# A change to a kernel

A Trainium2 kernel in raw Bass. Each change is traced through the code before it is run; then its result is given, and at the end why.

## The inputs

The reference program's inputs, by name, type and shape:

~~~text
x: float32 [16, 512, 128]
adj: int32 [16, 512, 512]
L0_gnn_W: float32 [128, 128]
L0_gnn_a_1: float32 [128, 1]
L0_gnn_a_2: float32 [128, 1]
L0_gnn_a_12: float32 [128, 128]
L0_gnn_W_1: float32 [128, 128]
L0_gnn_W_2: float32 [128, 128]
L0_ffn_gate_w: float32 [128, 16]
L0_ffn_gate_b: float32 [16]
L0_ffn_w1: float32 [16, 128, 256]
L0_ffn_b1: float32 [16, 256]
L0_ffn_w2: float32 [16, 256, 128]
L0_ffn_b2: float32 [16, 128]
L0_ffn_gamma: float32 [128]
L0_ffn_beta: float32 [128]
~~~

## The kernel

This version passes the check below. Parts that the changes do not touch are left out, as marked.

~~~python
from contextlib import ExitStack
import concourse.bass as bass
from concourse import mybir
F32 = mybir.dt.float32
BF16 = mybir.dt.bfloat16
I32 = mybir.dt.int32
U32 = mybir.dt.uint32
ALU = mybir.AluOpType
ACT = mybir.ActivationFunctionType
AX_X = mybir.AxisListType.X
P = 128
ALPHA = 0.2
NEG_INF = -9e15
EPS = 1e-5
FAR = float(1 << 20)
def graph_attention_and_routed_experts(nc, x, adj, W, a_1, a_2, a_12, W_1, W_2, gate_w, gate_b, w1, b1, w2, b2,
                                       gamma, beta, out):
    G, N, D = x.shape
    TPG = N // P
    TILES = G * TPG
    TOK = G * N
    E, _, F = w1.shape
    FC = F // P
    K = 2
    assert D == P and N == 512 and FC == 2 and E == 16
    META = 2
    ROW = D + META
    BIN = TOK + P
    PAD_ROW = E * BIN
    TU = 16
    XS = 8
    XR = TU // XS
    XT = TOK * K // P + E
    XC = 2
    XP = XT // XC
    assert XT % TU == 0
    TURNS = XT // TU
    assert 2 * (TURNS - 1) == G
    YB = 4
    AHEAD = 2
    BEFORE = 2
    bins = nc.dram_tensor("expert_bins", (PAD_ROW + P, ROW), F32, kind="Internal").ap()
    results = nc.dram_tensor("expert_results", (TOK * K, D), F32, kind="Internal").ap()
    with ExitStack() as ctx:
        def sb(name, shape, dt=F32):
            return ctx.enter_context(nc.sbuf_tensor(name, shape, dt))
        def sem(name):
            return ctx.enter_context(nc.semaphore(name))
        bank = [ctx.enter_context(nc.psum_tensor(f"bank{i}", [P, 512], F32)) for i in range(8)]
        ident = sb("ident", [P, P])
        ident_bf = sb("ident_bf", [P, P], BF16)
        ones_bf = sb("ones_bf", [P, P], BF16)
# ... lines 53 to 56 left out
        ones = sb("ones", [P, P])
        half = sb("half", [P, 2 * TPG])
        pad_rows = sb("pad_rows", [P, ROW])
        W_sb = sb("W_sb", [P, D])
# ... lines 61 to 63 left out
        WT = sb("WT", [P, D])
# ... lines 65 to 76 left out
        b2_all = sb("b2_all", [P, E * D])
        gamma_all = sb("gamma_all", [P, D])
        beta_all = sb("beta_all", [P, D])
        x_sb = sb("x_sb", [P, TILES, D])
        token2 = sb("token2", [P, TILES])
        ay4 = sb("ay4", [P, TILES])
        row_min = sb("row_min", [P, TPG])
        row_sum = sb("row_sum", [P, TILES])
        gap = sb("gap", [P, TPG])
        gate_exp = sb("gate_exp", [P, TPG])
        gate_sum = sb("gate_sum", [P, TPG])
        with ExitStack() as graph_only:
            adj_sb = graph_only.enter_context(nc.sbuf_tensor("adj_sb", [P, TPG, N], I32))
            no_edge = graph_only.enter_context(nc.sbuf_tensor("no_edge", [P, TPG, N], BF16))
            relu4 = graph_only.enter_context(nc.sbuf_tensor("relu4", [P, 2, N], F32))
            prob = graph_only.enter_context(nc.sbuf_tensor("prob", [P, TPG, N], F32))
        yy = sb("yy", [P, YB, TPG, K * D])
        outn = sb("outn", [P, YB, TPG, D])
        feat = sb("feat", [P, TPG, D])
        featT = sb("featT", [P, 2, N])
        qT = sb("qT", [P, 2, N])
        vh = sb("vh", [P, 2, TPG, 2 * D])
        probT = sb("probT", [P, 2, N])
        z = sb("z", [P, TPG, D])
        zneg = sb("zneg", [P, TPG, D])
        rinv = sb("rinv", [P, TPG])
        bn = sb("bn", [P, 2 * TPG, 6])
        mv = sb("mv", [P, 2 * TPG, 2])
        var_eps = sb("var_eps", [P, 2 * TPG])
        rstd = sb("rstd", [P, 2 * TPG])
        row = sb("row", [P, TPG, D])
        row_out = sb("row_out", [P, 2, K, TPG, ROW])
# ... lines 109 to 123 left out
        PADC = 8
        scan = [sb(f"scan{i}", [P, PADC + E]) for i in range(2)]
        passed = sb("passed", [P, XC, E])
        passed_ends = sb("passed_ends", [P, XC, E])
        col = sb("col", [P, 4, XC])
        diag = sb("diag", [P, 2, XT])
        first_row_i = sb("first_row_i", [P, XT], I32)
        expert_i = sb("expert_i", [P, BEFORE + XT + AHEAD], I32)
        xg = sb("xg", [P, XS, ROW])
        xgT = sb("xgT", [P, 2, P])
        w1_cur = sb("w1_cur", [P, 4, F])
        hidT = sb("hidT", [P, 4, F])
        y = sb("y", [P, XS, D])
        dest = sb("dest", [P, XS], U32)
        shift = sb("shift", [P, 2 * TPG])
        s_early, s_gnn_w, s_late, s_const = sem("early_loaded"), sem("gnn_weights_loaded"), sem("late_loaded"), sem("constants_made")
        s_wt, s_wt_sb = sem("setup_matmul_done"), sem("setup_copied")
        s_x, s_adj = sem("x_loaded"), sem("adj_loaded")
        s_mask = sem("mask_made")
        s_bn, s_bn1, s_bn2 = sem("first_stats_made"), sem("feat_stats_made"), sem("row_stats_made")
        s_mv1, s_mv2 = sem("feat_variances_made"), sem("row_variances_made")
        s_rs1, s_rs2 = sem("feat_rstd_made"), sem("row_rstd_made")
        s_row_out, s_row_kept, s_slots = sem("row_out_copied"), sem("row_kept"), sem("slot_steps")
        s_pow = [sem("feat_rstd_step"), sem("row_rstd_step")]
        s_feat, s_x2n = sem("feat_made"), sem("rows_made")
        s_ft, s_ft_sb = sem("featT_done"), sem("featT_copied")
        s_qt, s_qt_sb = sem("qT_done"), sem("qT_copied")
# ... lines 151 to 158 left out
        s_member, s_rank, s_slot = sem("member_made"), sem("rank_done"), sem("slots_made")
        s_bin = [sem(f"rows_in_bins_{b}") for b in range(2)]
        s_tab, s_tab_done, s_pad = sem("table_steps"), sem("table_made"), sem("padding_written")
        s_diag, s_spread = sem("table_diagonals_made"), sem("table_spread")
        s_padrow = sem("pad_tile_written")
        s_xg = [sem(f"tokens_loaded_{u}") for u in range(XS)]
        s_tx, s_xgt = sem("xgT_done"), sem("xgT_copied")
        s_wc, s_mm1, s_hr = sem("w1_copied"), sem("hidden_done"), sem("hidden_relu_made")
        s_mm2, s_y = sem("expert_out_done"), sem("expert_out_made")
        s_sc = [sem(f"results_scattered_{u}") for u in range(XS)]
        s_gap, s_gexp, s_biased = sem("gap_made"), sem("gate_exp_made"), sem("bias_added")
        s_yy = [sem(f"results_loaded_{u}") for u in range(YB)]
        s_sum, s_fs, s_beta = sem("tokens_summed"), sem("final_stats"), sem("beta_added")
        s_shift = sem("final_shift_made")
        s_fg, s_fmv, s_frs, s_fn, s_fo = sem("gamma_used"), sem("final_var"), sem("final_rstd"), sem("final_normed"), sem("final_made")
        s_out = sem("out_stored")
        s_settled = {name: sem(f"waited_{name}") for name in ("Pool", "DVE")}
        def wait_for(eng, s, value):
            if not isinstance(value, int) or value > 0:
                eng.wait_ge(s, value)
        def settle(eng):
            eng.sem_inc(s_settled[eng.engine.name], 1)
        def tiles_of(array, k):
            return array[:, k * TPG:(k + 1) * TPG] if isinstance(k, int) else array[:, bass.ds(k * TPG, TPG)]
        def xg_of(k):
            return x_sb[:, k * TPG:(k + 1) * TPG, :] if isinstance(k, int) else x_sb[:, bass.ds(k * TPG, TPG), :]
        res_v = results.rearrange("(g i p k) d -> g p i (k d)", g=G, p=P, k=K)
        def load_results(eng, g, b):
            src = res_v[g] if isinstance(g, int) else res_v[bass.ds(g, 1)].rearrange("a p i d -> p (a i) d")
            eng.dma_start(yy[:, b, :, :], src).then_inc(s_yy[b], 16)
        def last_turns(eng, body):
            for g in range(YB):
                body(g, g)
            with eng.Fori(1, G // YB - 1) as h:
                for b in range(YB):
                    body(h * YB + b, b)
            for g in range(G - YB, G + YB):
                body(g, g % YB)
        def tile_at(array, k, i):
            t = k * TPG + i
            return array[:, bass.ds(t, 1)] if not isinstance(t, int) else array[:, t:t + 1]
        class Steps:
            def __init__(self, eng, s, turn, each, done=0):
                self.eng, self.s, self.turn, self.each, self.n = eng, s, turn, each, done
            def did(self, ins):
                ins.then_inc(self.s, 1)
                self.n += 1
            def wait(self):
                self.eng.wait_ge(self.s, self.turn * self.each + self.n)
            def end(self):
                assert self.n == self.each, (self.n, self.each)
        def turns(eng, body):
            for k in range(-2, 4):
                body(k, k % 2, k // 2)
            with eng.Fori(2, G // 2 - 1) as h:
                for b in range(2):
                    body(h * 2 + b, b, h)
            for k in range(G - 2, G + 3):
                body(k, k % 2, k // 2)
        def has(k, back):
            return not isinstance(k, int) or 0 <= k - back < G
        named = [0]
        def int_registers(eng, table, at, n, high):
            named[0] += 1
            regs = [eng.alloc_register(f"{table.name}_{named[0]}_{i}") for i in range(n)]
            eng.reg_load(regs, table[0:1, bass.ds(at, n)] if not isinstance(at, int) else table[0:1, at:at + n])
            out = [nc.s_assert_within(eng.snap(r), 0, high, skip_runtime_bounds_check_because="made from counts")
                   for r in regs]
            return out, regs
        def free_registers(eng, regs):
            for r in regs:
                eng.free_register(r)
        GATE_STEPS, SLOT_STEPS = 4, 3
        def bin_wait(eng, b, n):
            if not isinstance(n, int) or n > 0:
                eng.wait_ge(s_bin[b], 16 * K * TPG * n)
        block = ctx.enter_context(nc.Block())
        @block.sync
        def _(sp):
            x_v = x.rearrange("g (i p) d -> g p i d", p=P)
            adj_v = adj.rearrange("g (i p) j -> g p i j", p=P)
            sp.dma_start(x_sb[:, 0:TPG, :], x_v[0]).then_inc(s_x, 16)
            sp.dma_start(adj_sb[:, :, :], adj_v[0]).then_inc(s_adj, 16)
            for g in range(1, 3):
                sp.wait_ge(s_x, 16 * g)
                sp.dma_start(x_sb[:, g * TPG:(g + 1) * TPG, :], x_v[g]).then_inc(s_x, 16)
            def load_adj(g):
                sp.wait_ge(s_mask, g)
                src = adj_v[g] if isinstance(g, int) else adj_v[bass.ds(g, 1)].rearrange("a p i j -> p (a i) j")
                sp.dma_start(adj_sb[:, :, :], src).then_inc(s_adj, 16)
            with sp.Fori(1, G - 2) as g:
                load_adj(g)
                sp.wait_ge(s_x, 16 * g + 32)
                sp.dma_start(x_sb[:, bass.ds((g + 2) * TPG, TPG), :],
                             x_v[bass.ds(g + 2, 1)].rearrange("a p i d -> p (a i) d")).then_inc(s_x, 16)
            for g in range(G - 2, G):
                load_adj(g)
            sp.wait_ge(s_const, 1)
            sp.dma_start(bins[PAD_ROW:PAD_ROW + P, :], pad_rows[:, :]).then_inc(s_padrow, 16)
            sp.wait_ge(s_padrow, 16)
            sp.wait_ge(s_tab, 1)
            for e0 in range(0, E, 8):
                at, regs = int_registers(sp, base_i, e0, 8, PAD_ROW)
                for e in range(8):
                    sp.dma_start(bins[bass.ds(at[e], P), :], pad_rows[:, :]).then_inc(s_pad, 16)
                free_registers(sp, regs)
            sp.wait_ge(s_pad, 16 * E)
            sp.wait_ge(s_tab_done, 1)
            for b in range(2):
                bin_wait(sp, b, G // 2)
            def loads(k):
                at, regs = int_registers(sp, first_row_i, k * TU, TU, PAD_ROW)
                for u in range(TU):
                    t = k * TU + u
                    wait_for(sp, s_tx, t - XS + 1)
                    wait_for(sp, s_y, t - XS + 1)
                    sp.dma_start(xg[:, u % XS, :], bins[bass.ds(at[u], P), :]).then_inc(s_xg[u % XS], 16)
                free_registers(sp, regs)
            loads(0)
            with sp.Fori(1, TURNS) as k:
                loads(k)
            for u in range(XS):
                sp.wait_ge(s_sc[u], 16 * TURNS * XR)
            out_v = out.rearrange("g (i p) d -> g p i d", p=P)
            def store(g):
                sp.wait_ge(s_fo, g + 1)
                dst = out_v[g] if isinstance(g, int) else out_v[bass.ds(g, 1)].rearrange("a p i d -> p (a i) d")
                sp.dma_start(dst, xg_of(g)).then_inc(s_out, 16)
            for g in range(YB):
                load_results(sp, g, g)
            with sp.Fori(0, G) as g:
                store(g)
            sp.wait_ge(s_out, 16 * G)
        @block.gpsimd
        def _(pool):
            nc.gpsimd.memset(ident[:, :], 0.0)
            nc.gpsimd.memset(before_bf[:, :], 1.0)
            nc.gpsimd.memset(ones_bf[:, :], 1.0)
            nc.gpsimd.memset(ones[:, :], 1.0)
            nc.gpsimd.memset(half[:, :], -0.5)
            nc.gpsimd.memset(pad_rows[:, :], 0.0).then_inc(s_early, 1)
            pool.wait_ge(s_early, 1)
            nc.gpsimd.memset(pad_rows[:, D:D + 1], FAR)
            nc.gpsimd.affine_select(ident[:, :], ident[:, :], [[-1, P]], ALU.not_equal, 1.0, base=0,
                                    channel_multiplier=1)
            nc.gpsimd.affine_select(before_bf[:, :], before_bf[:, :], [[1, P]], ALU.is_gt, 0.0, base=0,
                                    channel_multiplier=-1).then_inc(s_early, 1)
            pool.wait_ge(s_early, 2)
            nc.gpsimd.tensor_copy(ident_bf[:, :], ident[:, :])
            nc.gpsimd.iota(expert_no[:, :], [[1, E]], base=0, channel_multiplier=0,
                           allow_small_or_imprecise_dtypes=True)
            nc.gpsimd.iota(bin_start[:, :], [[BIN, E]], base=0, channel_multiplier=0,
# ... lines 311 to 317 left out
            def rstds(o, n, made, done):
                pool.wait_ge(made, n)
                settle(pool)
                nc.gpsimd.tensor_scalar(var_eps[:, o:o + TPG], mv[:, o:o + TPG, 1:2].rearrange("p a b -> p (a b)"), EPS,
                                        None, ALU.add).then_inc(s_pow[o // TPG], 1)
                pool.wait_ge(s_pow[o // TPG], n)
                nc.gpsimd.tensor_tensor(rstd[:, o:o + TPG], var_eps[:, o:o + TPG], half[:, o:o + TPG],
                                        ALU.pow).then_inc(done, 1)
            def scatter_rows(g, b):
                pool.wait_ge(s_slot, g + 1)
                pool.wait_ge(s_row_out, g + 1)
                settle(pool)
                for i in range(TPG):
                    for j in range(K):
                        nc.gpsimd.indirect_dma_start(bins, bass.IndirectOffsetOnAxis(ap=slots[:, b, i, j:j + 1], axis=0),
                                                     row_out[:, b, j, i, :], None).then_inc(s_bin[b], 16)
            def body(k, b, h):
                if has(k, -2):
                    rstds(0, k + 3, s_mv1, s_rs1)
                if has(k, 2):
                    rstds(TPG, k - 1, s_mv2, s_rs2)
                if has(k, 3):
                    scatter_rows(k - 3, 1 - b)
            turns(pool, body)
            def scatter_results(k):
                for u in range(TU):
                    pool.wait_ge(s_y, k * TU + u + 1)
                    settle(pool)
                    nc.gpsimd.indirect_dma_start(results, bass.IndirectOffsetOnAxis(ap=dest[:, u % XS:u % XS + 1], axis=0),
                                                 y[:, u % XS, :], None, bounds_check=TOK * K - 1,
                                                 oob_is_err=False).then_inc(s_sc[u % XS], 16)
            with pool.Fori(0, TURNS) as k:
                scatter_results(k)
            def final_rstd(g, o):
                pool.wait_ge(s_fmv, g + 1)
                wait_for(pool, s_fn, g - 1)
                settle(pool)
                nc.gpsimd.tensor_scalar(var_eps[:, o:o + TPG], mv[:, 0:TPG, 1:2].rearrange("p a b -> p (a b)"), K * K * EPS,
                                        None,
                                        ALU.add).then_inc(s_pow[0], 1)
                pool.wait_ge(s_pow[0], g + G + 1)
                nc.gpsimd.tensor_tensor(rstd[:, o:o + TPG], var_eps[:, o:o + TPG], half[:, 0:TPG], ALU.pow).then_inc(s_frs, 1)
            def last_stage(g, b):
                if has(g, 0):
                    final_rstd(g, b % 2 * TPG)
                if has(g, 2):
                    pool.wait_ge(s_fn, g - 1)
                    nc.gpsimd.tensor_tensor(outn[:, (b - 2) % YB, :, :], outn[:, (b - 2) % YB, :, :],
                                            gamma_all[:, :].rearrange("p (a d) -> p a d", a=1).to_broadcast((P, TPG, D)),
                                            ALU.mult).then_inc(s_fg, 1)
            pool.wait_ge(s_late, 16 * 5)
            last_turns(pool, last_stage)
        @block.scalar
        def _(act):
            def bcast(v, n):
                return v.rearrange("(a n) -> a n", a=1).to_broadcast((P, n))
            for dst, src in ((W_sb[:, :], W), (a12_sb[:, :], a_12), (a1_sb[:, :], a_1), (a2_sb[:, :], a_2),
                             (W21[:, 0:D], W_2), (W21[:, D:2 * D], W_1), (gate_sb[:, :], gate_w),
                             (b1_rows[:, :], b1.rearrange("e (c p) -> (e c) p", p=P)),
                             (gate_bias[:, :], bcast(gate_b, E))):
                act.dma_start(dst, src).then_inc(s_gnn_w, 16)
            act.dma_start(w1_sb[:, :].rearrange("p (e f) -> p e f", e=E), w1.rearrange("e p f -> p e f")).then_inc(s_late, 16)
            act.dma_start(w2_sb[:, :].rearrange("p (a d) -> p a d", d=D),
                          w2.rearrange("e (c p) d -> p (e c) d", p=P)).then_inc(s_late, 16)
            act.dma_start(b2_all[:, :], bcast(b2.rearrange("e d -> (e d)"), E * D)).then_inc(s_late, 16)
            act.dma_start(gamma_all[:, :], bcast(gamma, D)).then_inc(s_late, 16)
            act.dma_start(beta_all[:, :], bcast(beta, D)).then_inc(s_late, 16)
            act.preload_act_table(ACT.Exp)
            def pt_copy(g, i):
                n = g * TPG + i
                act.wait_ge(s_pt, n + 1)
                wait_for(act, s_pv, n - 1)
                nc.scalar.copy(probT[:, 0, :], bank[2][:, :]).then_inc(s_pta, 1)
            def relu(k, i):
                act.wait_ge(s_s, k * TPG + i + 1)
                if i == 0:
                    act.wait_ge(s_ay, k + 1)
                nc.scalar.activation(relu4[:, i % 2, :], bank[i % 2][:, :], ACT.Relu, bias=tile_at(ay4, k, i),
                                     scale=4.0).then_inc(s_relu, 1)
            def exps(k, i):
                act.wait_ge(s_em, k * TPG + i + 1)
                nc.scalar.activation(prob[:, i, :], prob[:, i, :], ACT.Exp, bias=row_min[:, i:i + 1], scale=-1.0,
                                     accum_out=tile_at(row_sum, k, i)).then_inc(s_exp, 1)
            def elu_exp(g):
                act.wait_ge(s_zneg, g + 1)
                nc.scalar.activation(zneg[:, :, :], zneg[:, :, :], ACT.Exp).then_inc(s_e, 1)
            def rows_copy(g):
                act.wait_ge(s_x2t, g + 1)
                nc.scalar.copy(x2T[:, :], bank[7][:, :]).then_inc(s_x2t_sb, 1)
            def products_copy(k, b):
                for pair in range(2):
                    act.wait_ge(s_hv, 2 * k + pair + 1)
                    if pair == 0:
                        wait_for(act, s_z, k - 1)
                    nc.scalar.copy(vh[:, b, 2 * pair:2 * pair + 2, :].rearrange("p a b -> p (a b)"),
                                   bank[4 + pair][:, :]).then_inc(s_hv_sb, 1)
            def features_copy(g, b):
                act.wait_ge(s_ft, g + 1)
                nc.scalar.copy(featT[:, b, :], bank[4][:, :]).then_inc(s_ft_sb, 1)
            def queries_copy(g, b):
                act.wait_ge(s_qt, g + 1)
                nc.scalar.activation(qT[:, b, :], bank[5][:, :], ACT.Identity, bias=u1[:, :]).then_inc(s_qt_sb, 1)
            def rows_out(g, b, before):
                act.wait_ge(s_x2n, g + 1)
                bin_wait(act, b, before)
                nc.scalar.copy(row_out[:, b, 0, :, 0:D], row[:, :, :])
                nc.scalar.copy(row_out[:, b, 1, :, 0:D], row[:, :, :]).then_inc(s_row_out, 1)
            def gate_exps(g):
                act.wait_ge(s_gap, g + 1)
                wait_for(act, s_slot, g)
                nc.scalar.activation(gate_exp[:, :], gap[:, :], ACT.Exp).then_inc(s_gexp, 1)
            def body(k, b, h):
                if has(k, 0):
                    relu(k, 0)
                if has(k, 1):
                    pt_copy(k - 1, 0)
                if has(k, 0):
                    relu(k, 1)
                    exps(k, 0)
                if has(k, 3):
                    rows_copy(k - 3)
                if has(k, 0):
                    products_copy(k, b)
                if has(k, 1):
                    pt_copy(k - 1, 2)
                if has(k, 2):
                    elu_exp(k - 2)
                if has(k, 0):
                    exps(k, 1)
                    relu(k, 2)
                if has(k, -1):
                    features_copy(k + 1, 1 - b)
                if has(k, 3):
                    rows_out(k - 3, 1 - b, h - 2 + b)
                    gate_exps(k - 3)
                if has(k, 0):
                    relu(k, 3)
                    exps(k, 3)
                if has(k, -1):
                    queries_copy(k + 1, 1 - b)
                if has(k, 0):
                    exps(k, 2)
            act.wait_ge(s_wt_sb, 4)
            turns(act, body)
            def x_copy(t, u):
                act.wait_ge(s_tx, t + 1)
                wait_for(act, s_mm1, t - 1)
                nc.scalar.copy(xgT[:, u % 2, :], bank[u % 2][:, 0:P]).then_inc(s_xgt, 1)
            def w1_copy(t, u, e):
                wait_for(act, s_mm1, t - 3)
                nc.scalar.copy(w1_cur[:, u % 4, :], w1_sb[:, bass.ds(e * F, F)]).then_inc(s_wc, 1)
            def ffn(k, first=False, last=False):
                no, regs = int_registers(act, expert_i, k * TU + BEFORE, TU + AHEAD, E - 1)
                if first:
                    w1_copy(0, 0, no[0])
                    w1_copy(1, 1, no[1])
                for u in range(TU):
                    t = k * TU + u
                    if not (last and u + AHEAD >= TU):
                        w1_copy(t + AHEAD, u + AHEAD, no[u + AHEAD])
                    act.wait_ge(s_mm1, t + 1)
                    wait_for(act, s_mm2, t - 3)
                    for c in range(FC):
                        r = nc.scalar.activation(hidT[:, u % 4, c * P:(c + 1) * P], bank[2 + u % 2][:, c * P:(c + 1) * P],
                                                 ACT.Relu, bias=b1_cols[:, bass.ds(no[u] * FC + c, 1)])
                    r.then_inc(s_hr, 1)
                    if not (last and u + 2 >= TU):
                        x_copy(t + 2, u)
                free_registers(act, regs)
            act.wait_ge(s_tab_done, 1)
            act.wait_ge(s_late, 16 * 5)
            x_copy(0, 0)
            x_copy(1, 1)
            ffn(0, first=True)
            with act.Fori(1, TURNS - 1) as k:
                ffn(k)
            ffn(TURNS - 1, last=True)
            def last_stage(g, b):
                if has(g, 1):
                    act.wait_ge(s_shift, g)
                    wait_for(act, s_fo, g - YB)
                    o = (b + 1) % 2 * TPG
                    for i in range(TPG):
                        r = nc.scalar.activation(outn[:, (b - 1) % YB, i, :], yy[:, (b - 1) % YB, i, 0:D],
                                                 ACT.Identity, bias=shift[:, o + i:o + i + 1], scale=rstd[:, o + i:o + i + 1])
                    r.then_inc(s_fn, 1)
                    if not isinstance(g, int) or g - 1 + YB < G:
                        act.wait_ge(s_fn, g)
                        load_results(act, g - 1 + YB, (b - 1) % YB)
            last_turns(act, last_stage)
        @block.tensor
        def _(pe):
            mm = nc.tensor.matmul
            pe.wait_ge(s_const, 1)
            pe.wait_ge(s_gnn_w, 16 * 9)
            nc.tensor.transpose(bank[0][:, 0:P], W_sb[:, :], ident[:, :])
            nc.tensor.transpose(bank[0][:, P:2 * P], a12_sb[:, :], ident[:, :])
            nc.tensor.transpose(bank[0][:, 2 * P:2 * P + E * FC], b1_rows[:, :], ident[0:E * FC, 0:E * FC]).then_inc(s_wt, 1)
            pe.wait_ge(s_wt_sb, 3)
            mm(bank[1][:, 0:D], a12T[:, :], WT[:, :], start=True, stop=True)
            mm(bank[1][:, D:D + 1], WT[:, :], a1_sb[:, :], start=True, stop=True)
            mm(bank[1][:, D + 1:D + 2], WT[:, :], a2_sb[:, :], start=True, stop=True).then_inc(s_wt, 1)
            pe.wait_ge(s_wt_sb, 6)
            mm(bank[2][:, 0:D], WT[:, :], C_sb[:, :], start=True, stop=True).then_inc(s_wt, 1)
            pe.wait_ge(s_wt_sb, 7)
            def prob_transposes(g, i):
                pe.wait_ge(s_exp, g * TPG + i + 1)
                wait_for(pe, s_ptd if i % 2 else s_pta, g * 2 + i // 2)
                for c in range(TPG):
                    last = nc.tensor.transpose(bank[2 + i % 2][:, c * P:(c + 1) * P], prob[:, i, c * P:(c + 1) * P],
                                               ident[:, :])
                last.then_inc(s_pt, 1)
            def scores(k, b, i):
                if i == 0:
                    pe.wait_ge(s_mask, k + 1)
                    pe.wait_ge(s_qt_sb, k + 1)
                wait_for(pe, s_em, k * TPG + i - 1)
                mm(bank[i % 2][:, :], ident_bf[:, :], no_edge[:, i, :], start=True, stop=False)
                mm(bank[i % 2][:, :], qT[:, b, i * P:(i + 1) * P], featT[:, b, :], start=False, stop=True).then_inc(s_s, 1)
            def values(g, b, i):
                if i == 0:
                    wait_for(pe, s_z, g)
                    pe.wait_ge(s_hv_sb, 2 * g + 2)
                pe.wait_ge(s_ptd if i % 2 else s_pta, g * 2 + i // 2 + 1)
                for c in range(TPG):
                    last = mm(bank[6][:, i * P:(i + 1) * P], probT[:, i % 2, c * P:(c + 1) * P], vh[:, b, c, 0:D],
# ... lines 544 to 554 left out
            def features_products(k, b):
                pe.wait_ge(s_ay, k + 1)
                for i in range(TPG):
                    last = mm(bank[4 + i // 2][:, (i % 2) * 2 * D:(i % 2 + 1) * 2 * D],
                              featT[:, b, i * P:(i + 1) * P], W21[:, :], start=True, stop=True)
                    if i % 2:
                        last.then_inc(s_hv, 1)
            def rows_transposes(g):
                pe.wait_ge(s_x2n, g + 1)
                wait_for(pe, s_slot, g)
                for c in range(TPG):
                    last = nc.tensor.transpose(bank[7][:, c * P:(c + 1) * P], row[:, c, :], ident[:, :])
                last.then_inc(s_x2t, 1)
            def logits(g):
                pe.wait_ge(s_x2t_sb, g + 1)
                for c in range(TPG):
                    last = mm(bank[7][:, E * (c + 1):E * (c + 2)], x2T[:, c * P:(c + 1) * P], gate_sb[:, :],
                              start=True, stop=True)
                last.then_inc(s_logit, 1)
            def features_transposes(g):
                pe.wait_ge(s_feat, g + 1)
                wait_for(pe, s_hv_sb, 2 * g - 1)
                for i in range(TPG):
                    last = nc.tensor.transpose(bank[4][:, i * P:(i + 1) * P], feat[:, i, :], ident[:, :])
                last.then_inc(s_ft, 1)
            def queries(g, b):
                pe.wait_ge(s_ft_sb, g + 1)
                wait_for(pe, s_hv_sb, 2 * g)
                mm(bank[5][:, :], M_sb[:, :], featT[:, b, :], start=True, stop=True).then_inc(s_qt, 1)
            def row_logits(g, b):
                pe.wait_ge(s_ft_sb, g + 1)
                for i in range(TPG):
                    last = mm(bank[4][:, i:i + 1], featT[:, b, i * P:(i + 1) * P], u2[:, :], start=True, stop=True)
                last.then_inc(s_small, 1)
            def body(k, b, h):
                if has(k, 1):
                    prob_transposes(k - 1, 0)
                if has(k, 0):
                    scores(k, b, 0)
                if has(k, 1):
                    prob_transposes(k - 1, 1)
                if has(k, 0):
                    scores(k, b, 1)
                if has(k, 3):
                    rows_transposes(k - 3)
                if has(k, 0):
                    features_products(k, b)
                if has(k, 3):
                    logits(k - 3)
                if has(k, 1):
                    prob_transposes(k - 1, 2)
                    prob_transposes(k - 1, 3)
                    values(k - 1, 1 - b, 0)
                if has(k, 0):
                    scores(k, b, 2)
                if has(k, -1):
                    features_transposes(k + 1)
                if has(k, 3):
                    ranks(k - 3)
                if has(k, 0):
                    scores(k, b, 3)
                if has(k, 1):
                    values(k - 1, 1 - b, 1)
                if has(k, -1):
                    queries(k + 1, 1 - b)
                    row_logits(k + 1, 1 - b)
                if has(k, 1):
                    values(k - 1, 1 - b, 2)
                    values(k - 1, 1 - b, 3)
# ... lines 624 to 630 left out
            def x_transpose(t, k, u):
                pe.wait_ge(s_xg[u % XS], 16 * (k * XR + u // XS + 1))
                nc.tensor.transpose(bank[u % 2][:, 0:P], xg[:, u % XS, 0:D], ident[:, :]).then_inc(s_tx, 1)
            def ffn(k, first=False, last=False):
                no, regs = int_registers(pe, expert_i, k * TU, TU + BEFORE, E - 1)
                for u in range(TU):
                    t = k * TU + u
                    pe.wait_ge(s_xgt, t + 1)
                    pe.wait_ge(s_wc, t + 1)
                    wait_for(pe, s_hr, t - 1)
                    for c in range(FC):
                        m1 = mm(bank[2 + u % 2][:, c * P:(c + 1) * P], w1_cur[:, u % 4, c * P:(c + 1) * P],
                                xgT[:, u % 2, :], start=True, stop=True)
                    m1.then_inc(s_mm1, 1)
                    if not (first and u < BEFORE):
                        second(t - BEFORE, (u - BEFORE) % 4, no[u])
                    if not (last and u + 2 >= TU):
                        if u + 2 < TU:
                            x_transpose(t + 2, k, u + 2)
                        else:
                            x_transpose(t + 2, k + 1, u + 2 - TU)
                if last:
                    for u in range(BEFORE):
                        second(TURNS * TU - BEFORE + u, (TU - BEFORE + u) % 4, no[TU + u])
                free_registers(pe, regs)
            def second(t, b, e):
                pe.wait_ge(s_hr, t + 1)
                wait_for(pe, s_biased, t - 1)
                for c in range(FC):
                    m2 = mm(bank[6 + b % 2][:, 0:D], hidT[:, b, c * P:(c + 1) * P],
                            w2_sb[:, bass.ds((e * FC + c) * D, D)], start=(c == 0), stop=(c == FC - 1))
                m2.then_inc(s_mm2, 1)
            x_transpose(0, 0, 0)
            x_transpose(1, 0, 1)
            ffn(0, first=True)
            with pe.Fori(1, TURNS - 1) as k:
                ffn(k)
            ffn(TURNS - 1, last=True)
        @block.vector
        def _(dve):
            V = nc.vector
            setup = Steps(dve, s_wt_sb, 0, 7)
            dve.wait_ge(s_wt, 1)
            setup.did(V.tensor_copy(WT[:, :], bank[0][:, 0:P]))
            setup.did(V.tensor_copy(a12T[:, :], bank[0][:, P:2 * P]))
            setup.did(V.tensor_copy(b1_cols[:, :], bank[0][:, 2 * P:2 * P + E * FC]))
            dve.wait_ge(s_wt, 2)
            setup.did(V.tensor_copy(u1[:, :], bank[1][:, D:D + 1]))
            setup.did(V.tensor_copy(u2[:, :], bank[1][:, D + 1:D + 2]))
            setup.did(V.tensor_copy(C_sb[:, :], bank[1][:, 0:D]))
            dve.wait_ge(s_wt, 3)
            setup.did(V.tensor_copy(M_sb[:, :], bank[2][:, 0:D]))
            def xt(k, i):
                t = k * TPG + i
                return x_sb[:, t, :] if isinstance(t, int) else x_sb[:, bass.ds(t, 1), :].rearrange("p a d -> p (a d)")
            def mask(k):
                dve.wait_ge(s_adj, 16 * (k + 1))
                wait_for(dve, s_s, k * TPG)
                V.tensor_scalar(no_edge[:, :, :], adj_sb[:, :, :], 0.0, NEG_INF, ALU.is_le, ALU.mult).then_inc(s_mask, 1)
            def stats(k, o, s_stats, s_made):
                settle(dve)
# ... lines 692 to 698 left out
                last.then_inc(s_made, 1)
            V.memset(mv[:, :, :], 1.0).then_inc(s_bn, 1)
            dve.wait_ge(s_bn, 1)
            def scores(k, i):
                dve.wait_ge(s_relu, k * TPG + i + 1)
                wait_for(dve, s_pt, (k - 1) * TPG + i + 1)
                settle(dve)
                V.tensor_tensor_reduce(prob[:, i, :], bank[i % 2][:, :], relu4[:, i % 2, :], -ALPHA, 3e38,
                                       ALU.add, ALU.min, row_min[:, i:i + 1]).then_inc(s_em, 1)
            def pt_copy(g, i):
                n = g * TPG + i
                dve.wait_ge(s_pt, n + 1)
                wait_for(dve, s_pv, n - 1)
                V.tensor_copy(probT[:, 1, :], bank[3][:, :]).then_inc(s_ptd, 1)
            def elu_parts(g, b):
# ... lines 714 to 722 left out
                dve.wait_ge(s_z, g + 1)
                V.tensor_scalar(zneg[:, :, :], z[:, :, :], 0.0, None, ALU.min).then_inc(s_zneg, 1)
            def elu_sum(g):
                zs = Steps(dve, s_zs, g, 3, 1)
# ... lines 727 to 749 left out
            def ay_copy(g):
                dve.wait_ge(s_small, g + 1)
                V.tensor_scalar(tiles_of(ay4, g), bank[4][:, 0:TPG], 4.0, None, ALU.mult).then_inc(s_ay, 1)
            def first_stats(g):
                dve.wait_ge(s_x, 16 * (g + 1))
                stats(g, 0, s_bn1, s_mv1)
            def body(k, b, h):
                if has(k, 1):
                    pt_copy(k - 1, 1)
                if has(k, 0):
                    scores(k, 0)
                if has(k, 2):
                    elu_parts(k - 2, b)
                if has(k, 0):
                    scores(k, 1)
                if has(k, -2):
                    first_stats(k + 2)
                if has(k, 3):
                    gate(k - 3)
                if has(k, 2):
                    elu_sum(k - 2)
                    stats(k - 2, TPG, s_bn2, s_mv2)
                if has(k, 0):
                    scores(k, 2)
                    scores(k, 3)
                if has(k, 1):
                    pt_copy(k - 1, 3)
                if has(k, 3):
                    slot(k - 3, 1 - b, h - 2 + b)
                if has(k, -1):
                    mask(k + 1)
                    ay_copy(k + 1)
                if has(k, -2):
                    features(k + 2)
                if has(k, 2):
                    rows(k - 2)
            def gate(g):
# ... lines 787 to 810 left out
                oh = onehot[:, :, :].rearrange("p (a k) e -> p a k e", k=K)
                V.tensor_tensor(member[:, :, :], oh[:, :, 0, :], oh[:, :, 1, :], ALU.add).then_inc(s_member, 1)
                s.end()
            def slot(g, b, before):
# ... lines 815 to 835 left out
                with nc.allow_low_precision(reason="summed in float32; row numbers are whole"):
                    V.tensor_reduce(slots[:, b, :, :].rearrange("p a k -> p (a k)"), picked[:, :, :], AX_X,
                                    ALU.add).then_inc(s_slot, 1)
                s.end()
            dve.wait_ge(s_const, 1)
# ... lines 841 to 882 left out
            tb.did(V.tensor_copy(expert_i[:, BEFORE:BEFORE + XT], bank[0][:, XT:2 * XT]))
            V.tensor_scalar(first_row_i[:, :], bank[0][:, 0:XT], float(PAD_ROW), None, ALU.min).then_inc(s_tab_done, 1)
            dve.wait_ge(s_late, 16 * 5)
            dve.wait_ge(s_tab_done, 1)
            def out_of(t, u, e, tn):
                v = u % XS
                dve.wait_ge(s_mm2, t + 1)
                wait_for(dve, s_sc[v], 16 * (tn * XR + u // XS))
                V.tensor_tensor(y[:, v, :], bank[6 + u % 2][:, 0:D], b2_all[:, bass.ds(e * D, D)], ALU.add).then_inc(s_biased, 1)
                V.tensor_copy(dest[:, v:v + 1], xg[:, v, D:D + 1])
                dve.wait_ge(s_biased, t + 1)
                V.scalar_tensor_tensor(out=y[:, v, :], in0=y[:, v, :], scalar=xg[:, v, D + 1:D + 2], in1=xg[:, v, 0:D],
                                       op0=ALU.mult, op1=ALU.add).then_inc(s_y, 1)
            def add_beta(g):
                V.tensor_tensor(xg_of(g), xg_of(g), beta_all[:, :].rearrange("p (a d) -> p a d", a=1).to_broadcast((P, TPG, D)),
                                ALU.add).then_inc(s_beta, 1)
            def ffn(k, first=False, last=False):
                no, regs = int_registers(dve, expert_i, k * TU, BEFORE + TU, E - 1)
                for u in range(TU):
                    t = k * TU + u
                    if u % XS == XS // 2 and not last:
                        add_beta(k * XR + u // XS)
                    if u >= BEFORE:
                        out_of(t - BEFORE, u - BEFORE, no[u], k)
                    elif not first:
                        out_of(t - BEFORE, TU - BEFORE + u, no[u], k - 1)
                if last:
                    for u in range(BEFORE):
                        out_of(TURNS * TU - BEFORE + u, TU - BEFORE + u, no[TU + u], TURNS - 1)
                free_registers(dve, regs)
            ffn(0, first=True)
            with dve.Fori(1, TURNS - 1) as k:
                ffn(k)
            ffn(TURNS - 1, last=True)
            def last_stage(g, b):
                if has(g, 0):
                    dve.wait_ge(s_yy[b], 16 * (g // YB) + 16 if isinstance(g, int) else (g - b) * (16 // YB) + 16)
                    V.tensor_tensor(yy[:, b, :, 0:D], yy[:, b, :, 0:D], yy[:, b, :, D:2 * D], ALU.add).then_inc(s_sum, 1)
                if has(g, YB):
                    dve.wait_ge(s_fg, g - YB + 1)
                    V.tensor_tensor(xg_of(g - YB), outn[:, b, :, :], xg_of(g - YB), ALU.add).then_inc(s_fo, 1)
                if has(g, 1):
                    o = (b + 1) % 2 * TPG
                    dve.wait_ge(s_frs, g)
                    V.scalar_tensor_tensor(out=shift[:, o:o + TPG], in0=mv[:, 0:TPG, 0:1].rearrange("p a b -> p (a b)"),
                                           scalar=-1.0, in1=rstd[:, o:o + TPG], op0=ALU.mult,
                                           op1=ALU.mult).then_inc(s_shift, 1)
                if has(g, 0):
                    dve.wait_ge(s_sum, g + 1)
                    settle(dve)
                    for i in range(TPG):
                        r = V.bn_stats(bn[:, i, :], yy[:, b, i, 0:D])
                    r.then_inc(s_fs, 1)
                    dve.wait_ge(s_fs, g + 1)
                    settle(dve)
                    for i in range(TPG):
                        r = V.bn_aggr(mv[:, i, :], bn[:, i, :])
                    r.then_inc(s_fmv, 1)
            dve.wait_ge(s_beta, G)
            last_turns(dve, last_stage)
_INS = ["x", "adj", "L0_gnn_W", "L0_gnn_a_1", "L0_gnn_a_2", "L0_gnn_a_12", "L0_gnn_W_1", "L0_gnn_W_2", "L0_ffn_gate_w",
        "L0_ffn_gate_b", "L0_ffn_w1", "L0_ffn_b1", "L0_ffn_w2", "L0_ffn_b2", "L0_ffn_gamma", "L0_ffn_beta"]
def kernel(**inputs):
    import numpy as _np
    import concourse.bacc as _bacc
    from concourse import mybir as _mybir
    from concourse.bass_utils import run_bass_kernel_spmd as _run
    nc = _bacc.Bacc("TRN2", target_bir_lowering=False, num_devices=1)
    arrays, args = {}, []
    for name in _INS:
        a = _np.ascontiguousarray(inputs[name])
        arrays[f"in_{name}_dram"] = a
        args.append(nc.dram_tensor(f"in_{name}_dram", a.shape, _mybir.dt.from_np(a.dtype), kind="ExternalInput").ap())
    out = nc.dram_tensor("out_0_dram", arrays["in_x_dram"].shape, _mybir.dt.float32, kind="ExternalOutput").ap()
    graph_attention_and_routed_experts(nc, *args, out)
    r = _run(nc, [arrays], core_ids=[0])
    return r.results[0]["out_0_dram"]
~~~

## The check

Each version is built for the chip and then run in the instruction-level simulator with its race detector on. The run must end, and the outputs must be finite and agree with the reference within bounds. A version can fail by a data race, a semaphore race, a deadlock, NaN or inf, wrong values, a read of memory that it has not written, or a refusal by the build. The simulator fills memory that was never written with NaN and refuses most reads of bytes that still belong to an earlier tile.

## Change 1, to the kernel above

~~~diff
--- before.py
+++ after.py
@@ -37,6 +37,8 @@
     TURNS = XT // TU
     assert 2 * (TURNS - 1) == G
     YB = 4
+    OB = 4
+    VB = 4
     AHEAD = 2
     BEFORE = 2
     bins = nc.dram_tensor("expert_bins", (PAD_ROW + P, ROW), F32, kind="Internal").ap()
@@ -91,7 +93,7 @@
             relu4 = graph_only.enter_context(nc.sbuf_tensor("relu4", [P, 2, N], F32))
             prob = graph_only.enter_context(nc.sbuf_tensor("prob", [P, TPG, N], F32))
         yy = sb("yy", [P, YB, TPG, K * D])
-        outn = sb("outn", [P, YB, TPG, D])
+        outn = sb("outn", [P, OB, TPG, D])
         feat = sb("feat", [P, TPG, D])
         featT = sb("featT", [P, 2, N])
         qT = sb("qT", [P, 2, N])
@@ -135,7 +137,10 @@
         hidT = sb("hidT", [P, 4, F])
         y = sb("y", [P, XS, D])
         dest = sb("dest", [P, XS], U32)
-        shift = sb("shift", [P, 2 * TPG])
+        final_mv = sb("final_mv", [P, VB, TPG, 2])
+        final_var = sb("final_var", [P, VB, TPG])
+        final_rstd = sb("final_rstd", [P, VB, TPG])
+        shift = sb("shift", [P, VB, TPG])
         s_early, s_gnn_w, s_late, s_const = sem("early_loaded"), sem("gnn_weights_loaded"), sem("late_loaded"), sem("constants_made")
         s_wt, s_wt_sb = sem("setup_matmul_done"), sem("setup_copied")
         s_x, s_adj = sem("x_loaded"), sem("adj_loaded")
@@ -168,6 +173,7 @@
         s_sc = [sem(f"results_scattered_{u}") for u in range(XS)]
         s_gap, s_gexp, s_biased = sem("gap_made"), sem("gate_exp_made"), sem("bias_added")
         s_yy = [sem(f"results_loaded_{u}") for u in range(YB)]
+        s_fvar = sem("final_var_made")
         s_sum, s_fs, s_beta = sem("tokens_summed"), sem("final_stats"), sem("beta_added")
         s_shift = sem("final_shift_made")
         s_fg, s_fmv, s_frs, s_fn, s_fo = sem("gamma_used"), sem("final_var"), sem("final_rstd"), sem("final_normed"), sem("final_made")
@@ -183,17 +189,8 @@
         def xg_of(k):
             return x_sb[:, k * TPG:(k + 1) * TPG, :] if isinstance(k, int) else x_sb[:, bass.ds(k * TPG, TPG), :]
         res_v = results.rearrange("(g i p k) d -> g p i (k d)", g=G, p=P, k=K)
-        def load_results(eng, g, b):
-            src = res_v[g] if isinstance(g, int) else res_v[bass.ds(g, 1)].rearrange("a p i d -> p (a i) d")
-            eng.dma_start(yy[:, b, :, :], src).then_inc(s_yy[b], 16)
-        def last_turns(eng, body):
-            for g in range(YB):
-                body(g, g)
-            with eng.Fori(1, G // YB - 1) as h:
-                for b in range(YB):
-                    body(h * YB + b, b)
-            for g in range(G - YB, G + YB):
-                body(g, g % YB)
+        def load_results(eng, g):
+            eng.dma_start(yy[:, g % YB, :, :], res_v[g]).then_inc(s_yy[g % YB], 16)
         def tile_at(array, k, i):
             t = k * TPG + i
             return array[:, bass.ds(t, 1)] if not isinstance(t, int) else array[:, t:t + 1]
@@ -280,14 +277,18 @@
             for u in range(XS):
                 sp.wait_ge(s_sc[u], 16 * TURNS * XR)
             out_v = out.rearrange("g (i p) d -> g p i d", p=P)
-            def store(g):
+            for g in range(YB):
+                load_results(sp, g)
+            for g in range(G):
+                if g + YB < G:
+                    sp.wait_ge(s_sum, g + 1)
+                    load_results(sp, g + YB)
+                if g >= 3:
+                    sp.wait_ge(s_fo, g - 2)
+                    sp.dma_start(out_v[g - 3], xg_of(g - 3)).then_inc(s_out, 16)
+            for g in range(G - 3, G):
                 sp.wait_ge(s_fo, g + 1)
-                dst = out_v[g] if isinstance(g, int) else out_v[bass.ds(g, 1)].rearrange("a p i d -> p (a i) d")
-                sp.dma_start(dst, xg_of(g)).then_inc(s_out, 16)
-            for g in range(YB):
-                load_results(sp, g, g)
-            with sp.Fori(0, G) as g:
-                store(g)
+                sp.dma_start(out_v[g], xg_of(g)).then_inc(s_out, 16)
             sp.wait_ge(s_out, 16 * G)
         @block.gpsimd
         def _(pool):
@@ -348,25 +349,22 @@
                                                  oob_is_err=False).then_inc(s_sc[u % XS], 16)
             with pool.Fori(0, TURNS) as k:
                 scatter_results(k)
-            def final_rstd(g, o):
-                pool.wait_ge(s_fmv, g + 1)
-                wait_for(pool, s_fn, g - 1)
-                settle(pool)
-                nc.gpsimd.tensor_scalar(var_eps[:, o:o + TPG], mv[:, 0:TPG, 1:2].rearrange("p a b -> p (a b)"), K * K * EPS,
-                                        None,
-                                        ALU.add).then_inc(s_pow[0], 1)
-                pool.wait_ge(s_pow[0], g + G + 1)
-                nc.gpsimd.tensor_tensor(rstd[:, o:o + TPG], var_eps[:, o:o + TPG], half[:, 0:TPG], ALU.pow).then_inc(s_frs, 1)
-            def last_stage(g, b):
-                if has(g, 0):
-                    final_rstd(g, b % 2 * TPG)
-                if has(g, 2):
-                    pool.wait_ge(s_fn, g - 1)
-                    nc.gpsimd.tensor_tensor(outn[:, (b - 2) % YB, :, :], outn[:, (b - 2) % YB, :, :],
-                                            gamma_all[:, :].rearrange("p (a d) -> p a d", a=1).to_broadcast((P, TPG, D)),
-                                            ALU.mult).then_inc(s_fg, 1)
+            def final_power(g):
+                pool.wait_ge(s_fvar, g + 1)
+                nc.gpsimd.tensor_tensor(final_rstd[:, g % VB, :], final_var[:, g % VB, :], half[:, 0:TPG], ALU.pow).then_inc(s_frs, 1)
+            def gamma_product(g):
+                pool.wait_ge(s_fn, g + 1)
+                nc.gpsimd.tensor_tensor(outn[:, g % OB, :, :], outn[:, g % OB, :, :],
+                                        gamma_all[:, :].rearrange("p (a d) -> p a d", a=1).to_broadcast((P, TPG, D)),
+                                        ALU.mult).then_inc(s_fg, 1)
             pool.wait_ge(s_late, 16 * 5)
-            last_turns(pool, last_stage)
+            for g in range(G + 1):
+                if g < G:
+                    final_power(g)
+                if g >= 1:
+                    if g < G:
+                        pool.wait_ge(s_shift, g + 1)
+                    gamma_product(g - 1)
         @block.scalar
         def _(act):
             def bcast(v, n):
@@ -492,19 +490,15 @@
             with act.Fori(1, TURNS - 1) as k:
                 ffn(k)
             ffn(TURNS - 1, last=True)
-            def last_stage(g, b):
-                if has(g, 1):
-                    act.wait_ge(s_shift, g)
-                    wait_for(act, s_fo, g - YB)
-                    o = (b + 1) % 2 * TPG
-                    for i in range(TPG):
-                        r = nc.scalar.activation(outn[:, (b - 1) % YB, i, :], yy[:, (b - 1) % YB, i, 0:D],
-                                                 ACT.Identity, bias=shift[:, o + i:o + i + 1], scale=rstd[:, o + i:o + i + 1])
-                    r.then_inc(s_fn, 1)
-                    if not isinstance(g, int) or g - 1 + YB < G:
-                        act.wait_ge(s_fn, g)
-                        load_results(act, g - 1 + YB, (b - 1) % YB)
-            last_turns(act, last_stage)
+            def normalise(g):
+                act.wait_ge(s_shift, g + 1)
+                wait_for(act, s_fo, g - OB + 1)
+                for i in range(TPG):
+                    r = nc.scalar.activation(outn[:, g % OB, i, :], bank[4 + g % 4][:, i * P:(i + 1) * P], ACT.Identity,
+                                             bias=shift[:, g % VB, i:i + 1], scale=final_rstd[:, g % VB, i:i + 1])
+                r.then_inc(s_fn, 1)
+            for g in range(G):
+                normalise(g)
         @block.tensor
         def _(pe):
             mm = nc.tensor.matmul
@@ -666,6 +660,14 @@
             with pe.Fori(1, TURNS - 1) as k:
                 ffn(k)
             ffn(TURNS - 1, last=True)
+            pe.wait_ge(s_biased, TURNS * TU)
+            for g in range(G):
+                pe.wait_ge(s_yy[g % YB], 16 * (g // YB + 1))
+                wait_for(pe, s_fn, g - 3)
+                for j in range(K):
+                    last = mm(bank[4 + g % 4][:, :].rearrange("p (a d) -> p a d", a=TPG), ident[:, :],
+                              yy[:, g % YB, :, j * D:(j + 1) * D], start=(j == 0), stop=(j == K - 1))
+                last.then_inc(s_sum, 1)
         @block.vector
         def _(dve):
             V = nc.vector
@@ -914,32 +916,37 @@
             with dve.Fori(1, TURNS - 1) as k:
                 ffn(k)
             ffn(TURNS - 1, last=True)
-            def last_stage(g, b):
-                if has(g, 0):
-                    dve.wait_ge(s_yy[b], 16 * (g // YB) + 16 if isinstance(g, int) else (g - b) * (16 // YB) + 16)
-                    V.tensor_tensor(yy[:, b, :, 0:D], yy[:, b, :, 0:D], yy[:, b, :, D:2 * D], ALU.add).then_inc(s_sum, 1)
-                if has(g, YB):
-                    dve.wait_ge(s_fg, g - YB + 1)
-                    V.tensor_tensor(xg_of(g - YB), outn[:, b, :, :], xg_of(g - YB), ALU.add).then_inc(s_fo, 1)
-                if has(g, 1):
-                    o = (b + 1) % 2 * TPG
-                    dve.wait_ge(s_frs, g)
-                    V.scalar_tensor_tensor(out=shift[:, o:o + TPG], in0=mv[:, 0:TPG, 0:1].rearrange("p a b -> p (a b)"),
-                                           scalar=-1.0, in1=rstd[:, o:o + TPG], op0=ALU.mult,
-                                           op1=ALU.mult).then_inc(s_shift, 1)
-                if has(g, 0):
-                    dve.wait_ge(s_sum, g + 1)
-                    settle(dve)
-                    for i in range(TPG):
-                        r = V.bn_stats(bn[:, i, :], yy[:, b, i, 0:D])
-                    r.then_inc(s_fs, 1)
-                    dve.wait_ge(s_fs, g + 1)
-                    settle(dve)
-                    for i in range(TPG):
-                        r = V.bn_aggr(mv[:, i, :], bn[:, i, :])
-                    r.then_inc(s_fmv, 1)
+            def final_stats(g):
+                dve.wait_ge(s_sum, g + 1)
+                for i in range(TPG):
+                    r = V.bn_stats(bn[:, i, :], bank[4 + g % 4][:, i * P:(i + 1) * P])
+                r.then_inc(s_fs, 1)
+            def final_shift(g):
+                dve.wait_ge(s_frs, g + 1)
+                V.scalar_tensor_tensor(out=shift[:, g % VB, :], in0=final_mv[:, g % VB, :, 0:1].rearrange("p a b -> p (a b)"),
+                                       scalar=-1.0, in1=final_rstd[:, g % VB, :], op0=ALU.mult,
+                                       op1=ALU.mult).then_inc(s_shift, 1)
+            def final_variance(g):
+                dve.wait_ge(s_fs, g + 1)
+                for i in range(TPG):
+                    r = V.bn_aggr(final_mv[:, g % VB, i, :], bn[:, i, :])
+                r.then_inc(s_fmv, 1)
+                dve.wait_ge(s_fmv, g + 1)
+                V.tensor_scalar(final_var[:, g % VB, :], final_mv[:, g % VB, :, 1:2].rearrange("p a b -> p (a b)"), K * K * EPS,
+                                None, ALU.add).then_inc(s_fvar, 1)
+            def final_sum(g):
+                dve.wait_ge(s_fg, g + 1)
+                V.tensor_tensor(xg_of(g), outn[:, g % OB, :, :], xg_of(g), ALU.add).then_inc(s_fo, 1)
             dve.wait_ge(s_beta, G)
-            last_turns(dve, last_stage)
+            for g in range(G + 3):
+                if g < G:
+                    final_stats(g)
+                if 1 <= g <= G:
+                    final_shift(g - 1)
+                if g < G:
+                    final_variance(g)
+                if 2 <= g < G + 2:
+                    final_sum(g - 2)
 _INS = ["x", "adj", "L0_gnn_W", "L0_gnn_a_1", "L0_gnn_a_2", "L0_gnn_a_12", "L0_gnn_W_1", "L0_gnn_W_2", "L0_ffn_gate_w",
         "L0_ffn_gate_b", "L0_ffn_w1", "L0_ffn_b1", "L0_ffn_w2", "L0_ffn_b2", "L0_ffn_gamma", "L0_ffn_beta"]
 def kernel(**inputs):
~~~

### Trace

1. Diff, hunk by hunk.
 - `OB = 4`, `VB = 4`; `outn` becomes `[P, OB, TPG, D]`.
 - New SBUF `final_mv`, `final_var`, `final_rstd`; `shift` becomes `[P, VB, TPG]`. New semaphore `s_fvar`.
 - `load_results` takes a Python `g`; `last_turns` goes.
 - SP: all loads of `yy` and delayed stores, waits on `s_sum` and `s_fo`.
 - Pool: `final_power`, `gamma_product`; the epsilon add leaves Pool.
 - ACT: `normalise` reads `bank[4 + g % 4]`, and no longer issues loads.
 - PE: two identity matmuls per g into banks 4 to 7, increments `s_sum`.
 - DVE: `final_stats`, `final_shift`, `final_variance`, `final_sum`; four `settle` and `yy` add lines go.

2. Space and aliasing. `graph_only` holds 8192 + 4096 + 4096 + 8192 = 24576 bytes per partition, and is closed before `yy`. `yy` is 4·4·256·4 = 16384 and `outn` 4·4·128·4 = 8192, again 24576. With `OB = 4` the size of `outn` is unchanged, so the overlay does not spread to `feat`. The new small tensors add 128 + 64 + 64 bytes and `shift` grows by 32. The full total cannot be formed and the growth is small.

3. Do the first `yy` loads come too early? They still follow `sp.wait_ge(s_sc[u], 16 * TURNS * XR)` for every u, so all scatters have landed. Those depend on the whole graph phase, so the aliased graph buffers are dead. Closed.

4. Reload of `yy`. At g=0 SP waits `s_sum` ≥ 1 and loads group 4 into slot 0. `s_sum` is put on the second matmul of g, the last reader of the slot. The Trainium skill says matmuls complete in program order, so the first matmul is done too. At g=G-5 it loads G-1; for g ≥ G-4 nothing is loaded. PE waits `s_yy[g % YB]` ≥ 16·(g//4+1): 16 for g=0..3, 32 for g=4. The next load on the same semaphore is issued only after PE met the former one, so just one load per semaphore is in flight and a partial count cannot be mistaken.

5. The matmuls' operands. Output is `[P, 4, 128]` over 512 fp32, one whole bank; the moving operand is `yy[:, slot, :, j*D:(j+1)*D]`, also `[P, 4, 128]`, with row step 256; the stationary is `ident`, fp32. `start` on j=0 and `stop` on j=1 give slot-0 plus slot-1 expert outputs, the removed DVE add. The Trainium skill says `first_mm` clears a whole bank's bits over the quadrants written; no other group is open in that bank, and the output covers all of it. Legal and the same value.

6. Are banks 4 to 7 free at g=0? Banks 6 and 7 were last read by `V.tensor_tensor(y..., bank[6 + u % 2]...)`, which increments `s_biased`; its XT = TURNS·TU increments are awaited by `pe.wait_ge(s_biased, TURNS * TU)`. Bank 4 and 5 readers: `products_copy` (`s_hv_sb`, awaited in `values`), `features_copy` and `queries_copy` (`s_ft_sb`, `s_qt_sb`, awaited by PE), `ay_copy` (`s_ay`, awaited in `features_products`). The DVE and PE lines left out cannot be examined, though their DVE work precedes all the `s_biased` increments. Closed on what is printed.

7. Bank reuse. PE at g=4 writes bank 4 again after `s_fn` ≥ 1, which is `normalise(0)`. Its other reader, `final_stats(0)`, precedes it: `s_fs` 1 → `bn_aggr` → `s_fvar` 1 → `final_power(0)` → `s_frs` 1 → `s_shift` 1 → `normalise(0)`. For g=G-1 the wait is G-4, group G-5, same bank. Could DVE and ACT read one bank at once? ACT reads bank of g only after that chain from g's `bn_stats`. While ACT reads g, DVE reads g+1 or later, up to g+3, another bank; g+4 needs the PE write that waits for ACT. No collision.

8. Same-engine DVE dependences without `settle`. `bn_aggr` has `dve.wait_ge(s_fs, g + 1)`; the epsilon add has `dve.wait_ge(s_fmv, g + 1)`; both waits name completion of the last of four in-order instructions. `bn_stats(g+1)` overwrites `bn` only after `s_fmv` ≥ g+1 was met. `settle` only increments a semaphore that no printed line waits on; `wait_ge` stays in each place, and ACT's loops of four already run with a wait and no `settle`. Does dropping it alter order? No printed order rests on it.

9. `final_var` slot g%4. DVE rewrites it at g after `final_shift(g-1)` waited `s_frs` ≥ g, so `final_power(g-4)` is long done. At g=0..3 each slot is fresh and written before `s_fvar`. `final_mv` slot: its readers are the epsilon add (`s_fvar` → `s_frs`, awaited) and `final_shift(g-4)`; before iteration g, `final_sum(g-3)` met `s_fg`, which stems from `s_fn` and `s_shift` of later groups than g-4. Ordered.

10. `final_rstd` slot. Pool rewrites it at g. Iteration g-1 waited `s_shift` ≥ g, so DVE's read for g-4 is over, and `gamma_product(g-2)` waited `s_fn` ≥ g-1, so ACT's read is over. `shift` slot: before DVE's `final_shift(g)` at iteration g+1, iteration g ran `final_sum(g-2)`, which needs `s_fg` ≥ g-1, hence `normalise(g-2)`. ACT's read of g-4 is done. Both close.

11. `outn` slot. `normalise(4)` waits `s_fo` ≥ 1, the final reader of slot 0. `gamma_product` waits `s_fn`, `final_sum` waits `s_fg`, the store waits `s_fo`: at g=3 it wants 1 and stores group 0; the tail waits G-2, G-1, G. `xg_of(g)` has beta under the retained `s_beta` wait. Every store is counted, 16·G.

12. Cycle of waits? DVE iteration 0: stats 0, variance 0. Pool iteration 0: power 0. DVE iteration 1: stats 1, `final_shift(0)` wants `s_frs` 1, present; variance 1. Pool iteration 1: power 1, then waits `s_shift` ≥ 2, which DVE gives at iteration 2 right after stats 2; that needs only `s_sum` 3. Pool then does `gamma_product(0)`, and DVE's `final_sum(0)`, placed after the shift, gets `s_fg` 1. At g general the same pattern holds: Pool's wait is met before DVE's sum. At the end, DVE iteration G gives `s_shift` G, Pool iteration G-1 passes and does product G-2; Pool iteration G skips the wait and does G-1; DVE iteration G+1 sums G-1. PE's `s_fn` ≥ g-3 and ACT's `s_fo` ≥ g-3 look four groups back, already retired by DVE iteration g-1. SP's `s_fo` ≥ g-2 needs stats through g-1, whose loads are issued. No cycle.

13. Legality and formula. `bn_stats` and the activation read PSUM in fp32, which the Trainium skill allows for VectorE and ScalarE; Pool touches only SBUF. Shift = -mean·rstd, epsilon `K * K * EPS`, power by `half`: unchanged arithmetic. No semaphore changes to two incrementing engines; `s_sum` is now PE's only.

14. Weighing. No fault found. The riskiest new access is PE's rewrite of banks 4 to 7, closed by `wait_for(pe, s_fn, g - 3)` and at entry by `pe.wait_ge(s_biased, TURNS * TU)`. Residual doubt lies in dropped `settle` lines and left-out lines. The forecast is a pass.

Verdict before the run: it passes the check (chance of passing: 84 in 100).

### Result

The version passed the check. It also gave the right result on a Trainium2 chip.

## Why change 1 passed

A near version failed with a data race:

~~~text
RaceCondition: Single-core race (core 0)
WRITE(prob) without proper synchronization with prior op READ(feat) which is PE instruction #27, but this WRITE is only synchronized with PE instructions through #26.
Prior Instruction I-3204 :  PE Matmult wait:S[vh_copied]>=1 out=[dt.float32@bank4_set:[[512, 128], [1, 128]]] in=[dt.float32@ident_set:[[128, 128], [1, 128]], dt.float32@feat_set:[[512, 128], [1, 128]]] start_tensor_calc=True stop_tensor_calc=True is_transpose=True tile_size=(128, 128) tile_position=(0, 0) 
[cut]
~~~

From that version to this one:

~~~diff
--- before.py
+++ after.py
@@ -38,5 +38,5 @@
     assert 2 * (TURNS - 1) == G
     YB = 4
-    OB = 2
+    OB = 4
     VB = 4
     AHEAD = 2
~~~

The place easiest to break is the memory layout. `graph_only` is closed before `yy` is made, so `yy` and `outn` reuse its bytes. Per partition it held `adj_sb` 8192, `no_edge` 4096, `relu4` 4096 and `prob` 8192: 24576 bytes. `yy` takes 16384, and `outn` with `OB = 4` takes 4·4·128·4 = 8192, again 24576. So `feat`, allocated next, starts past `prob`. The line that keeps this is `OB = 4`, through `sb("outn", [P, OB, TPG, D])`.

The near version differs only in `OB = 2`. `outn` is then 4096 bytes and `feat` likely begins at byte 20480 of the reused region, exactly `prob[:, 2, :]`. Both are live in the graph phase. The message names READ(feat), a PE transpose, against WRITE(prob), ordered only through PE #26. The read fits `features_transposes`; the writer is likely the DVE `scores(k, 2)`, since the message does not print it. Its `s_relu` wait leads back to score matmuls, which PE issues before those transposes.

The rule, that a write and a prior read of the same bytes need an order between them, comes from the message; the layout is worked out from the code.

The late writes of `yy` and `outn` over graph buffers follow the `s_sc` waits on SP. The new bank reuse is held by `wait_for(pe, s_fn, g - 3)` and `pe.wait_ge(s_biased, TURNS * TU)`.

The trace in hindsight. The forecast was right. Step 2 decided it: it added both sides to 24576 bytes and said the overlay does not reach `feat`, the fault of the near version.

Step 1 says of DVE "four `settle` and `yy` add lines go"; the removed lines are two `settle(dve)` calls and one `yy` add, so the count of four holds only if the add's `s_yy` wait is included.

Step 7 says DVE may read "up to g+3" while ACT reads g. The limit is g+2: `final_sum(g)` closes DVE iteration g+2 and waits `s_fg` ≥ g+1, which follows `normalise(g)`. The bank conclusion stands.

Step 6 rested partly on left-out DVE and PE lines. The result settles that doubt and the one about dropped `settle` lines for this version.

To carry over. When a change resizes a buffer allocated just after a released group of buffers, add up in bytes whether the new buffers still cover the released region; if they fall short, check whether the next allocation is live together with the old ones.
